# A change to a kernel

A Trainium2 kernel in raw Bass. Each change is traced through the code before it is run; then its result is given, and at the end why.

## The inputs

The reference program's inputs, by name, type and shape:

~~~text
x: float32 [32, 128, 128]
ctx_1024: float32 [32, 77, 128]
mask_BxS2_bk0: bool [32, 77]
L0_attn_qkv_w: float32 [384, 128]
L0_attn_qkv_b: float32 [384]
L0_attn_proj_w: float32 [128, 128]
L0_attn_proj_b: float32 [128]
L0_xattn_rms_scale: float32 [128]
L0_xattn_q_w: float32 [4, 128, 32]
L0_xattn_kv_w: float32 [2, 1, 128, 32]
L0_xattn_out_w: float32 [4, 32, 128]
L0_ffn_clip_x: float32 [1]
L0_ffn_clip_down: float32 [1]
L0_ffn_w_gate: float32 [352, 128]
L0_ffn_w_up: float32 [352, 128]
L0_ffn_w_down: float32 [128, 352]
L1_attn_Wq: float32 [128, 128]
L1_attn_bq: float32 [128]
L1_attn_Wk: float32 [128, 128]
L1_attn_bk: float32 [128]
L1_attn_Wv: float32 [128, 128]
L1_attn_bv: float32 [128]
L1_xattn_ln1_w: float32 [128]
L1_xattn_ln1_b: float32 [128]
L1_xattn_ln2_w: float32 [128]
L1_xattn_ln2_b: float32 [128]
L1_xattn_Wq: float32 [128, 1024]
L1_xattn_Wkv: float32 [128, 2048]
L1_xattn_Wo: float32 [1024, 128]
L1_ffn_attn_mask: bool [512, 512]
L1_ffn_Wg: float32 [128, 16]
L1_ffn_Wq: float32 [16, 128, 64]
L1_ffn_bq: float32 [16, 64]
L1_ffn_Wkv: float32 [16, 128, 128]
L1_ffn_bkv: float32 [16, 128]
L1_ffn_Wo: float32 [16, 64, 128]
L1_ffn_bo: float32 [128]
L1_ffn_ln_g: float32 [128]
L1_ffn_ln_b: float32 [128]
L2_attn_Wq: float32 [128, 128]
L2_attn_Wk: float32 [128, 128]
L2_attn_Wv: float32 [128, 128]
L2_attn_Wo: float32 [128, 128]
L2_attn_bo: float32 [128]
L2_xattn_Wq: float32 [128, 512]
L2_xattn_Wkv: float32 [128, 1024]
L2_xattn_null_kv: float32 [2, 64]
L2_xattn_ln_q_g: float32 [512]
L2_xattn_ln_q_b: float32 [512]
L2_xattn_ln_out_g: float32 [512]
L2_xattn_ln_out_b: float32 [512]
L2_xattn_Wout: float32 [512, 128]
L2_ffn_shared_gate: float32 [256, 128]
L2_ffn_shared_up: float32 [256, 128]
L2_ffn_shared_down: float32 [128, 256]
L2_ffn_gate_w: float32 [8, 128, 256]
L2_ffn_up_w: float32 [8, 128, 256]
L2_ffn_down_w: float32 [8, 256, 128]
L2_ffn_router_w: float32 [8, 128]
L2_ffn_routing_bias: float32 [8]
L3_attn_W_DQ: float32 [128, 32]
L3_attn_b_DQ: float32 [32]
L3_attn_W_UQ: float32 [32, 1024]
L3_attn_b_UQ: float32 [1024]
L3_attn_W_DKV: float32 [128, 32]
L3_attn_b_DKV: float32 [32]
L3_attn_W_UK: float32 [32, 1024]
L3_attn_b_UK: float32 [1024]
L3_attn_W_UV: float32 [32, 1024]
L3_attn_b_UV: float32 [1024]
L3_attn_W_QR: float32 [32, 256]
L3_attn_b_QR: float32 [256]
L3_attn_W_KR: float32 [128, 32]
L3_attn_b_KR: float32 [32]
L3_attn_W_O: float32 [1024, 128]
L3_attn_b_O: float32 [128]
L3_xattn_Wv: float32 [8, 8]
L3_xattn_Wk: float32 [8, 8]
L3_xattn_Wq: float32 [8, 8]
L3_xattn_Wo: float32 [128, 128]
L3_xattn_bo: float32 [128]
L3_ffn_router_w: float32 [8, 128]
L3_ffn_w_gate: float32 [8, 128, 256]
L3_ffn_w_up: float32 [8, 128, 256]
L3_ffn_w_down: float32 [8, 256, 128]
~~~

## The kernel

This version passes the check below. Parts that the changes do not touch are left out, as marked.

~~~python
import numpy as np
from contextlib import ExitStack
import concourse.bass as bass
import concourse.mybir as mybir
F32 = mybir.dt.float32
BF16 = mybir.dt.bfloat16
U8 = mybir.dt.uint8
U32 = mybir.dt.uint32
I32 = mybir.dt.int32
ALU = mybir.AluOpType
ACT = mybir.ActivationFunctionType
AX = mybir.AxisListType
REDUCE_MAX = bass.bass_isa.ReduceOp.max
B, S, D = 32, 128, 128
SC = 77
# ... lines 16 to 19 left out
        self.sem, self.n = scope.semaphore(name), per_step
        scope.signals.append(self)
    def wait(self, eng, t, k):
        eng.wait_ge(self.sem, t * self.n + (k + 1))
    def wait_steps(self, eng, t):
        eng.wait_ge(self.sem, t * self.n + 1)
# ... lines 26 to 29 left out
        self.passed = self.semaphore("waits_passed")
        return self
    def sb(self, name, shape, dt=F32):
        return self.stack.enter_context(self.nc.sbuf_tensor(f"{self.name}_{name}", shape, dt))
    def ps(self, name, shape, dt=F32):
        return self.stack.enter_context(self.nc.psum_tensor(f"{self.name}_{name}", shape, dt))
    def semaphore(self, name):
        sem = self.nc.alloc_semaphore(f"{self.name}_{name}")
        self.sems.append(sem)
        return sem
    def counter(self, name, per_step=1):
        return Signal(self, name, per_step)
    def begin(self):
        for s in self.signals:
            self.nc.gpsimd.sem_inc(s.sem, 1)
        self.signals.clear()
        self.nc.all_engine_barrier()
# ... lines 47 to 51 left out
def settle(eng, passed):
    eng.sem_inc(passed, 1)
# ... lines 54 to 72 left out
        def _(dve):
            dve.wait_ge(made, 4)
            nc.vector.reduce_sum(c["mask8"][:, :], c["head_mask"][:, :, :], axis=AX.X)
    nc.clear_and_free_semaphores([made])
    nc.all_engine_barrier()
def normalize(nc, c, name, src, P, dstT, stages, scale=None, shift=None, token_out=None,
              loads=None):
    G, W = 8, 4
# ... lines 81 to 92 left out
        ps = [sc.ps(f"tp{i}", [128, 512]) for i in range(2)]
# ... lines 94 to 129 left out
            def _(sp):
                if loads:
                    loads["dma"](sp)
# ... lines 133 to 237 left out
def attention(nc, c, name, cfg, load, before):
    with Scope(nc, name) as sc:
        b = load(sc)
        start_loads(sc, b, before)
        H, U, TK = cfg["heads"], cfg["units"], cfg["keys"]
        NB, R = 2, min(4, U)
        LAG = 3
        WLAG = cfg["weigh_lag"]
        HU = H // U
# ... lines 247 to 249 left out
        KC = len(kchunks)
# ... lines 251 to 258 left out
        PT_sb = sc.sb("probs_t", [128, 2, HU, KC, 128])
        OT_sb = sc.sb("heads_out_t", [128, 2, WO // 128, 128])
        Sm = sc.sb("masked_scores", [128, NB, HU, TK]) if masked else None
        S_ps = [sc.ps(f"scores{i}", [128, 512]) for i in range(NB)]
        PT_ps = sc.ps("pt", [128, 512])
        O_ps = [sc.ps(f"o{i}", [128, 512]) for i in range(2)]
        pr_ps = [sc.ps(f"proj{i}", [128, 512]) for i in range(2)]
# ... lines 266 to 271 left out
        scored = sc.counter("scored", U)
        mask_part = sc.counter("mask_part", U)
        maxed = sc.counter("maxed", U)
        exped = sc.counter("exped", U)
        turned = sc.counter("turned", U)
        turned_copied = sc.counter("turned_copied", U)
        weighted = sc.counter("weighted", U)
        inverted = sc.counter("inverted", U)
        divided = sc.counter("divided", U)
        piece_copied = sc.counter("piece_copied", NP)
        out_filled = sc.counter("out_filled")
        biased = sc.counter("biased")
        added = sc.counter("added")
        loaded, nloads = b["loaded"], b["loads"]
# ... lines 286 to 307 left out
        with nc.Block() as block:
# ... lines 309 to 316 left out
                    for dst, src in b["tiles"](t, s):
# ... lines 318 to 342 left out
                    cfg["proj"](b, g, s, pr_ps[g % 2]).then_inc(projected.sem, 1)
# ... lines 344 to 350 left out
                    cfg["scores"](b, u, s, S_ps[u % NB]).then_inc(scored.sem, 1)
# ... lines 352 to 379 left out
                        last = nc.tensor.matmul(out_ps[:, 0:128], OT_sb[:, s, m, :], b["wo"](m),
                                                start=(m == 0), stop=(m == n - 1))
# ... lines 382 to 397 left out
                def before():
                    for g in range(GP):
                        proj(0, 0, g)
                def after():
                    for t, s, u in drain:
                        v = u + WLAG - LAG
                        if v < U:
                            turn(t, v)
                        weigh(t, s, u)
                    output(B - 1, (B - 1) % 2)
                steps(pe, before, slot, after)
            @block.scalar
            def _(act):
# ... lines 411 to 423 left out
                    cfg["copy"](b, g, s, pr_ps[g % 2]).then_inc(proj_copied.sem, 1)
# ... lines 425 to 433 left out
                def copy_piece(t, s, p):
# ... lines 435 to 437 left out
                    nc.scalar.activation(OT_sb[:, s, p * n:p * n + n, :], O_ps[s if NP == 1 else p][:, 0:PW],
                                         ACT.Copy).then_inc(piece_copied.sem, 1)
# ... lines 440 to 454 left out
                def before():
                    for g in range(GP):
                        copy_proj(0, 0, g)
                def after():
                    for old in drain:
                        finish(*old)
                steps(act, before, slot, after)
            @block.vector
            def _(dve):
                if "prepare_dve" in b:
                    b["prepare_dve"](dve)
                def maxima(t, s, u):
                    scored.wait(dve, t, u + 1)
                    if masked:
# ... lines 469 to 474 left out
                        src = Sm[:, u % NB, :, :]
                    else:
                        src = S_ps[u % NB][:, 0:HU * TK].rearrange("p (h k) -> p h k", h=HU)
                    nm = b["columns"](nmax, u) if "columns" in b else nmax[:, u * HU:(u + 1) * HU]
                    nc.vector.tensor_reduce(nm, src, AX.X, ALU.max, negate=True).then_inc(maxed.sem, 1)
                def copy_turned(t, u):
# ... lines 481 to 486 left out
                    else:
                        src = PT_ps[:, :].rearrange("p (h k q) -> p h k q", h=HU, k=KC)
# ... lines 489 to 491 left out
                def divide(t, s, u):
                    exped.wait(dve, t, u + 1)
                    sm = b["columns"](sums[:, s, :], u) if "columns" in b else sums[:, s, u * HU:(u + 1) * HU]
                    nc.vector.reciprocal(rsum[:, u % 2, :], sm).then_inc(inverted.sem, 1)
                    inverted.wait(dve, t, u + 1)
                    nc.vector.tensor_tensor(P_sb[:, u % R, :, :], P_sb[:, u % R, :, :],
                                            rsum[:, u % 2, :].unsqueeze(2).to_broadcast([128, HU, TK]), ALU.mult) \
                        .then_inc(divided.sem, 1)
                def add(t):
                    out_filled.wait(dve, t, 1)
                    if "bo" in b:
                        biased.wait(dve, t, 1)
                    settle(dve, sc.passed)
                    xs = c["x"][:, t, :]
                    nc.vector.tensor_tensor(xs, out_ps[:, 0:128], xs, ALU.add).then_inc(added.sem, 1)
# ... lines 507 to 509 left out
                def slot(t, s, u, first, last):
# ... lines 511 to 517 left out
                    maxima(t, s, u)
                    if post and u == cfg["post_slot"] and not last:
                        do_post(t + 1, 1 - s)
                    if u == U - 1 and not first:
                        add(t - 1)
                def after():
                    for u in (U - 2, U - 1):
                        divide(B - 1, (B - 1) % 2, u)
                    for u in range(U - LAG, U):
                        copy_turned(B - 1, u)
                    add(B - 1)
                steps(dve, (lambda: do_post(0, 0)) if post else (lambda: None), slot, after)
def loader(nc, sc, items, name="loaded"):
    loaded = sc.semaphore(name)
    def dma(sp):
        for dst, src in items:
            sp.dma_start(dst, src, allow_slow_non_contiguous=True).then_inc(loaded, 16)
    return dict(loaded=loaded, loads=len(items), dma=dma)
# ... lines 536 to 610 stand in the diff
    NQK = 128 + SC
    def load(sc):
        wq = sc.sb("wq", [128, 2, 4, 32])
        wk = sc.sb("wk", [128, 2, 4, 32])
        wv = sc.sb("wv", [128, 32])
        wo = sc.sb("wo", [128, 128])
        rms = sc.sb("rms", [128, 2])
        table = sc.sb("rope", [128, 2, NQK])
        cur = sc.sb("tile", [128, 2, NQK])
        raw = sc.sb("raw", [128, 2, NQK])
        turned = sc.sb("rotated", [128, 2, NQK])
        qk = sc.sb("qk_t", [128, 2, NQK])
        v = sc.sb("v", [SC, 2, 32])
# ... lines 624 to 626 left out
        scaled = sc.semaphore("weights_scaled")
        masks = sc.semaphore("masks_ready")
# ... lines 629 to 633 left out
        for half in range(2):
# ... lines 635 to 641 left out
        def prepare_act(act):
            nc.scalar.activation(rms[:, 1:2], rms[:, 0:1], ACT.Copy, bias=1.0).then_inc(scaled, 1)
            act.wait_ge(scaled, 1)
            for w in (wq[:, :, :, :], wk[:, :, :, :], wv[:, :]):
                last = nc.scalar.activation(w, w, ACT.Copy, scale=rms[:, 1:2])
            last.then_inc(scaled, 1)
        def prepare_dve(dve):
            dve.wait_ge(b["loaded"], 16 * b["loads"])
# ... lines 650 to 654 left out
            nc.vector.tensor_tensor(fill[:, :], fill[:, :], keep[:, :], ALU.add).then_inc(masks, 1)
            dve.wait_ge(masks, 3)
        b.update(wq=wq, wk=wk, wv=wv, cur=cur, raw=raw, turned=turned, qk=qk, vb=v, table=table,
                 prepare_act=prepare_act, prepare_dve=prepare_dve, prepared=(scaled, 2),
                 tiles=lambda t, s: [(cur[:, s, 0:128], c["nT"][:, bass.ds(t * 128, 128)]),
                                     (cur[:, s, 128:NQK], c["cT"][:, bass.ds(t * SC, SC)])],
                 mask=lambda t: (MASK_FILL, fill[:, bass.ds(t * SC, SC)]),
                 wo=lambda m: wo[:, :])
        return b
    def proj(b, g, s, bank):
# ... lines 665 to 667 left out
                nc.tensor.matmul(bank[:, o:o + 128], b["wq"][:, i, :, :].rearrange("p n h -> p (n h)"),
                                 b["cur"][:, s, 0:128], start=True, stop=True)
                last = nc.tensor.matmul(bank[:, o + 128:o + NQK], b["wk"][:, i, :, :].rearrange("p n h -> p (n h)"),
                                        b["cur"][:, s, 128:NQK], start=True, stop=True)
            return last
        return nc.tensor.matmul(bank[0:SC, 0:32], b["cur"][:, s, 128:NQK], b["wv"][:, :], start=True, stop=True)
    def copy(b, g, s, bank):
        if g == 0:
            return nc.scalar.activation(b["raw"][:, :, :], bank[:, 0:2 * NQK], ACT.Copy)
        return nc.scalar.activation(b["vb"][:, s, :], bank[0:SC, 0:32], ACT.Copy)
# ... lines 678 to 687 left out
    def scores(b, u, s, bank):
        r = slice(32 * u, 32 * u + 32)
        return nc.tensor.matmul(bank[:, 0:SC], b["qk"][r, s, 0:128], b["qk"][r, s, 128:NQK], start=True, stop=True)
    def weigh(b, h, s, bank, pts):
        return nc.tensor.matmul(bank[32 * h:32 * h + 32, 0:128], b["vb"][:, s, :], pts[0], start=True, stop=True)
# ... lines 693 to 696 left out
def l1_cross_attention(nc, c, T, before):
    H, HD = 16, 64
    NK = SC + 128
    def load(sc):
        wq = sc.sb("wq", [128, 1024])
        wkv = sc.sb("wkv", [128, 2048])
        wo = sc.sb("wo", [128, 8, 128])
        cur = sc.sb("tile", [128, 2, NK])
        q = sc.sb("q_t", [128, 2, 8, 128])
        k = sc.sb("k_t", [128, 2, 8, NK])
# ... lines 707 to 712 left out
        b.update(wq=wq, wkv=wkv, cur=cur, q=q, k=k, vb=v, columns=columns,
                 tiles=lambda t, s: [(cur[:, s, SC:NK], c["nT"][:, bass.ds(t * 128, 128)]),
                                     (cur[:, s, 0:SC], c["cT"][:, bass.ds(t * SC, SC)])],
                 wo=lambda m: wo[:, m, :])
# ... lines 717 to 721 left out
                last = nc.tensor.matmul(bank[:, m * 128:(m + 1) * 128], b["wq"][:, n * 128:(n + 1) * 128],
                                        b["cur"][:, s, SC:NK], start=True, stop=True)
# ... lines 724 to 741 left out
        part, half = (g - 6) // 2, (g - 6) % 2
        p = (SC, 128)[part]
        return nc.scalar.activation(b["vb"][0:p, s, part, half * 512:half * 512 + 512], bank[0:p, :], ACT.Copy)
    def scores(b, u, s, bank):
        r = slice(64 * (u % 2), 64 * (u % 2) + 64)
        for j in range(2):
            m = 2 * (u // 2) + j
            last = nc.tensor.matmul(bank[:, j * NK:(j + 1) * NK], b["q"][r, s, m, :], b["k"][r, s, m, :],
                                    start=True, stop=True)
        return last
    def weigh(b, h, s, bank, pts):
        r, m = 64 * (h % 2), h // 2 % 4
        for kc in range(2):
            last = nc.tensor.matmul(bank[r:r + 64, m * 128:(m + 1) * 128],
                                    b["vb"][0:(SC, 128)[kc], s, kc, h * HD:(h + 1) * HD], pts[kc],
                                    start=(kc == 0), stop=(kc == 1))
        return last
# ... lines 759 to 764 left out
def l3_attention(nc, c, T, before):
    H, DK, DC = 8, 128, 32
    DB = DC + 1
    KR = 64
    scale = float(DK + DC) ** -0.5
    with Scope(nc, "l3_prep") as pre:
# ... lines 771 to 777 left out
        filled, loaded = pre.semaphore("filled"), pre.semaphore("loaded")
        with Scope(nc, "l3_fold") as sc:
            ups = sc.sb("w_up", [DB, 3, H * DK])
            turned_w = sc.sb("w_up_t", [128, 3, H, DB])
            wo = sc.sb("wo", [128, H, 128])
            bo = sc.sb("bo", [1, 128])
            bias_row = sc.sb("bias_row", [1, 128])
            turned, copied, folded = (sc.semaphore(n) for n in ("turned", "copied", "folded"))
# ... lines 786 to 803 left out
            def dma(sp):
                sp.wait_ge(filled, 3)
                for dst, src in items:
                    sp.dma_start(dst, src, allow_slow_non_contiguous=True).then_inc(loaded, 16)
# ... lines 808 to 811 left out
            with nc.Block() as block:
                @block.tensor
                def _(pe):
                    pe.wait_ge(loaded, 16 * len(items))
# ... lines 816 to 831 left out
                    nc.tensor.matmul(b_ps[0:1, 0:128], c["ones"][0:1, 0:1], bo[:, :], start=False, stop=True) \
                        .then_inc(folded, 1)
                    pe.wait_ge(copied, 4)
                    nc.tensor.matmul(b_ps[:, 128:256], c["ones"][0:1, :], bias_row[:, :], start=True, stop=True) \
# ... lines 836 to 848 left out
        def load(sc):
            cur = sc.sb("tile", [128, 2, 128])
            cq = sc.sb("compressed_q", [DB, 128])
            kk = sc.sb("keys", [KR + 32, 2, 128])
            qq = sc.sb("queries", [KR + 32, 2, H, 128])
            v = sc.sb("values", [128, 2, DC])
            return dict(loaded=loaded, loads=len(items), dma=lambda sp: None, cur=cur, cq=cq, kk=kk, qq=qq, vb=v,
                        tiles=lambda t, s: [(cur[:, s, :], c["nT"][:, bass.ds(t * 128, 128)])],
                        wo=lambda m: wg[:, m, :], bo=bg[:, :])
        def proj(b, g, s, bank):
            if g == 0:
                nc.tensor.matmul(bank[0:DB, 0:128], wdq[:, :], b["cur"][:, s, :], start=True, stop=True)
                return nc.tensor.matmul(bank[0:KR + 32, 128:256], wdk[:, :], b["cur"][:, s, :], start=True, stop=True)
# ... lines 862 to 867 left out
        def copy(b, g, s, bank):
# ... lines 869 to 871 left out
            if g < 3:
                h = 4 * (g - 1)
                return nc.scalar.activation(b["qq"][:, s, h:h + 4, :], bank[0:KR + 32, :], ACT.Copy, scale=scale)
            return nc.scalar.activation(b["vb"][:, s, :], bank[:, 0:DC], ACT.Copy)
        def scores(b, u, s, bank):
            for j in range(2):
                last = nc.tensor.matmul(bank[:, j * 128:(j + 1) * 128], b["qq"][:, s, 2 * u + j, :], b["kk"][:, s, :],
                                        start=True, stop=True)
            return last
        def weigh(b, h, s, bank, pts):
            r = 32 * (h % 4)
            return nc.tensor.matmul(bank[r:r + 32, (h // 4) * 128:(h // 4 + 1) * 128], b["vb"][:, s, :], pts[0],
                                    start=True, stop=True)
        attention(nc, c, "l3_attn", dict(weigh_lag=3, heads=H, units=4, v_groups=(3,), keys=128, dv=DC, proj_groups=4, weigh=weigh,
                                         schedule=[[("p", 0)], [("p", 1)], [("p", 2)], [("p", 3), ("o", 0)]],
                                         key_chunks=[(0, 128)], proj=proj, copy=copy, scores=scores, first_feeds=True,
                                         unit_heads=lambda u: [2 * u + j for j in range(2)]), load,
                  lambda b: None)
def l3_cross_attention(nc, c, T, before):
    H, HD = 16, 8
    def load(sc):
# ... lines 893 to 902 stand in the diff
        items = [(wo[:, :], T["L3_xattn_Wo"]), (bo[:, :], row(T["L3_xattn_bo"]).to_broadcast([128, 128]))]
        for i, n in enumerate(("Wq", "Wk", "Wv")):
# ... lines 905 to 911 stand in the diff
                                    pattern=[[-HD, H]], channel_multiplier=1).then_inc(mask_made, 1)
            pool.wait_ge(mask_made, 2)
            nc.gpsimd.affine_select(out=diag[:, :], in_=diag[:, :], compare_op=ALU.is_ge, fill=0.0, base=HD - 1,
                                    pattern=[[HD, H]], channel_multiplier=-1).then_inc(mask_made, 1)
        def prepare_dve(dve):
            dve.wait_ge(mask_made, 3)
            dve.wait_ge(b["loaded"], 16 * b["loads"])
            for i in range(3):
                last = nc.vector.tensor_tensor(w[:, i, :].rearrange("p (h d) -> p h d", h=H),
# ... lines 921 to 954 stand in the diff
        count[0] += 1
        ins.then_inc(part, 1)
        dve.wait_ge(part, count[0])
    def bc(ap):
        return ap.unsqueeze(2).to_broadcast([128, n, m])
    src = val
    for r in range(2):
        then(nc.vector.tensor_reduce(w["top"][:, r, 0:n], src, AX.X, ALU.max))
        then(nc.vector.tensor_tensor(w["eq"], src, bc(w["top"][:, r, 0:n]), ALU.is_equal))
        then(nc.vector.tensor_scalar(w["eq"], w["eq"], -float(m), float(m), ALU.mult, ALU.add))
        then(nc.vector.tensor_tensor(w["eq"], w["eq"], first_of, ALU.add))
        then(nc.vector.tensor_reduce(w["index"][:, r, 0:n], w["eq"], AX.X, ALU.min))
        then(nc.vector.tensor_tensor(w["hot"][r], first_of, bc(w["index"][:, r, 0:n]), ALU.is_equal))
        if r == 0:
            then(nc.vector.tensor_scalar(w["rest"], w["hot"][0], -1.0e38, None, ALU.mult))
            then(nc.vector.tensor_tensor(w["rest"], w["rest"], val, ALU.add))
            src = w["rest"]
    return then
def route_and_mix(nc, c, T, name, E, sigmoid_first, router, bias, experts, before):
    shared = len(experts) > 1
    NE = E + (1 if shared else 0)
    G, N = 4, B // 4
    with Scope(nc, name) as sc:
# ... lines 978 to 981 left out
        cur = sc.sb("tiles", [128, 2, 512])
# ... lines 983 to 995 left out
        start_loads(sc, dict(dma=dma), before)
        with Scope(nc, name + "_route") as rt:
# ... lines 998 to 1000 left out
            w = dict(top=rt.sb("top", [128, 2, B]), index=rt.sb("top_index", [128, 2, B]),
                     eq=rt.sb("eq", [128, B, E])[:, :, :], rest=rt.sb("rest", [128, B, E])[:, :, :],
                     hot=[rt.sb(f"hot{i}", [128, B, E])[:, :, :] for i in range(2)])
# ... lines 1004 to 1008 left out
            index_made, values_ready, top_part, gates_ready, sig_done = (
                rt.semaphore(n) for n in ("index_made", "values_ready", "top_part", "gates_ready", "sig_done"))
            rt.begin()
            with nc.Block() as block:
                @block.gpsimd
                def _(pool):
                    nc.gpsimd.iota(iota_i[:, :, :], pattern=[[0, B], [1, E]], base=0, channel_multiplier=0) \
                        .then_inc(index_made, 1)
                @block.tensor
                def _(pe):
                    pe.wait_ge(rl["loaded"], 16 * rl["loads"])
# ... lines 1020 to 1029 left out
                                    last = nc.tensor.matmul(o, c["ones"][0:1, :], rb[:, :], start=False, stop=True)
                            last.then_inc(routed[s].sem, 1)
                @block.scalar
                def _(act):
                    with act.Fori(0, N // 2) as it:
                        routed[1].wait_steps(act, it)
                        settle(act, rt.passed)
                        nc.scalar.activation(cur[:, 1, :], c["nT"][:, bass.ds((it * 2 + 1) * 512, 512)],
                                             ACT.Copy).then_inc(tile_ready[1].sem, 1)
# ... lines 1039 to 1043 left out
                    if not sigmoid_first:
                        act.wait_ge(gates_ready, 1)
                        nc.scalar.activation(gates[:, :, :], w["top"][:, :, :], ACT.Sigmoid).then_inc(sig_done, 1)
# ... lines 1047 to 1054 left out
                        nc.vector.tensor_copy(cur[:, 0, :], c["nT"][:, bass.ds(it * 1024, 512)]) \
# ... lines 1056 to 1086 left out
        weighted = sc.counter("weighted", NE)
        added = sc.counter("added", NE)
# ... lines 1089 to 1093 left out
        def steps(eng, body, last):
            body(0, 0, True)
            with eng.Fori(0, (N - 2) // 2) as it:
                for s in range(2):
                    body(it * 2 + 1 + s, (1 + s) % 2, False)
            body(N - 1, (N - 1) % 2, False)
            last(N - 1, (N - 1) % 2)
# ... lines 1101 to 1108 left out
                    nc.gpsimd.tensor_copy(cur[:, s, :], c["nT"][:, bass.ds(t * 512, 512)]).then_inc(tile_ready.sem, 1)
# ... lines 1110 to 1155 left out
            def _(act):
                def body(t, s, first):
                    for n in range(2 * NE):
                        hidden_done.wait(act, t, n + 1)
                        two_back(h_done, act, t, n)
                        nc.scalar.activation(SG[:, n % 2, :], gu[n % 2][0][:, :], ACT.Silu).then_inc(silu_done.sem, 1)
                steps(act, body, lambda t, s: None)
# ... lines 1163 to 1195 left out
    scale = float(D) ** -0.5
    with Scope(nc, "l1_attn") as sc:
        w = sc.sb("w", [128, 3, 128])
        bq = sc.sb("bq", [128, 1])
        bk = sc.sb("bk", [128, 1])
        bv = sc.sb("bv", [1, 128])
        bq_s = sc.sb("bq_scaled", [128, 1])
        causal = sc.sb("causal", [128, 128])
        cur = sc.sb("tiles", [128, 2, 512])
        q = sc.sb("q_t", [128, 2, 512])
        k = sc.sb("k_t", [128, 2, 512])
        v = sc.sb("v", [128, 2, G, 128])
        Sm = sc.sb("masked", [128, 2, G, 128])
        P = sc.sb("probs", [128, 2, G, 128])
# ... lines 1210 to 1217 left out
        s_ps, o_ps = sc.ps("s_ps", [128, 512]), sc.ps("o_ps", [128, 512])
        names = ("tile_ready", "qk_done", "v_done", "qk_copied", "scored", "masked", "maxed", "exped", "inverted",
                 "v_scaled", "out_done", "added")
        tile_ready, qk_done, v_done, qk_copied, scored, masked_, maxed, exped, inverted, v_scaled, out_done, added = (
            sc.counter(n) for n in names)
# ... lines 1223 to 1238 left out
                    nc.gpsimd.tensor_copy(cur[:, s, :], c["nT"][:, bass.ds(t * 512, 512)]).then_inc(tile_ready.sem, 1)
# ... lines 1240 to 1316 left out
def l2_attention(nc, c, T, before):
    G, N, H = 4, B // 4, 16
# ... lines 1319 to 1469 left out
def l2_cross_attention(nc, c, T, before):
    H, HD, I = 8, 64, 512
    NK = SC + 1
# ... lines 1473 to 1751 left out
def l0_ffn(nc, c, T, before):
    QMAX, MAGIC = 127.0, 12582912.0
    I = 352
# ... lines 1755 to 1791 left out
            def _(pool):
                pool.wait_ge(scaled, 1)
                nc.gpsimd.partition_all_reduce(amax[:, 0:1], mx[:, 0:1], 128, REDUCE_MAX) \
                    .then_inc(all_max, 1)
            @block.scalar
            def _(act):
                act.wait_ge(b["loaded"], 16 * b["loads"])
                nc.scalar.activation(clip[:, :], clip[:, :], ACT.Sigmoid).then_inc(clipped, 1)
# ... lines 1800 to 1915 left out
            def _(pool):
                pool.wait_ge(scaled, 3)
                nc.gpsimd.partition_all_reduce(amax[:, 1:2], mx[:, 0:1], 128, REDUCE_MAX) \
                    .then_inc(all_max, 1)
# ... lines 1920 to 2050 left out
                def _(sp):
                    sp.dma_start(rows.rearrange("(p s) d -> p s d", s=B), tok[:, :, :]).then_inc(stored, 16)
                    sp.wait_ge(stored, 16)
                @block.gpsimd
                def _(pool):
                    nc.gpsimd.iota(iota_i[:, :, :], pattern=[[0, E], [1, B]], base=0, channel_multiplier=0)
                    nc.gpsimd.iota(base_i[:, :], pattern=[[0, 1]], base=0, channel_multiplier=B).then_inc(index_made, 1)
# ... lines 2058 to 2121 left out
                def _(pool):
                    for e in range(E):
                        for k in range(CAP):
                            nc.gpsimd.indirect_dma_start(
                                out=hg[:, e, k, :], out_offset=None, in_=rows,
                                in_offset=bass.IndirectOffsetOnAxis(ap=idx[:, e, k:k + 1], axis=0)).then_inc(gathered[e // GE], 16)
# ... lines 2128 to 2200 left out
                def _(pe):
                    pe.wait_ge(summed, 4)
                    nc.tensor.transpose(s_ps[:, :], att[:, :, :].rearrange("p n e -> p (n e)"), c["ident"][:, :]) \
                        .then_inc(turned, 1)
                    pe.wait_ge(part, 4)
                    nc.tensor.transpose(p_ps[:, :], pt[:, :], c["ident"][0:64, 0:64]).then_inc(back, 1)
                @block.scalar
                def _(act):
                    act.wait_ge(part, 2)
                    nc.scalar.activation(pt[:, :], s_ps[:, :], ACT.Exp, bias=nm[:, 0:1], scale=scale,
                                         accum_out=ssum[:, 0:1]).then_inc(exped, 1)
# ... lines 2212 to 2252 left out
                def _(sp):
                    sp.wait_ge(scattered, 16 * E * CAP)
                    sp.dma_start(tok[:, :, :], rows.rearrange("(p s) d -> p s d", s=B)).then_inc(fetched, 16)
                    sp.wait_ge(fetched, 16)
# ... lines 2257 to 2328 left out
                def _(dve):
                    gain_and_add(dve, nc.vector, part[0], slice(0, 22))
                @block.gpsimd
                def _(pool):
                    gain_and_add(pool, nc.gpsimd, part[1], slice(22, B))
def program(nc, T, out, stop):
    with ExitStack() as keep:
        def sb(name, shape, dt=F32):
            return keep.enter_context(nc.sbuf_tensor(name, shape, dt))
# ... lines 2338 to 2345 left out
            def _(sp):
                sp.dma_start(c["x"][:, :, :], T["x"].rearrange("b s d -> s b d")).then_inc(inputs_in, 16)
                sp.dma_start(c["ctx"][:, :, :], T["ctx_1024"].rearrange("b s d -> s b d")).then_inc(inputs_in, 16)
                sp.wait_ge(inputs_in, 32)
# ... lines 2350 to 2365 left out
                    def _(sp):
                        b["dma"](sp)
                        sp.wait_ge(b["loaded"], 16 * b["loads"])
# ... lines 2369 to 2394 left out
            def _(sp):
                sp.dma_start(out.rearrange("b s d -> s b d"), c["x"][:, :, :]).then_inc(stored, 16)
                sp.wait_ge(stored, 16)
# ... lines 2398 to 2430 left out
~~~

## The check

Each version is built for the chip and then run in the instruction-level simulator with its race detector on. The run must end, and the outputs must be finite and agree with the reference within bounds. A version can fail by a data race, a semaphore race, a deadlock, NaN or inf, wrong values, a read of memory that it has not written, or a refusal by the build. The simulator fills memory that was never written with NaN and refuses most reads of bytes that still belong to an earlier tile.

## Change 1, to the kernel above

~~~diff
--- before.py
+++ after.py
@@ -536,75 +536,328 @@
 def start_loads(sc, b, before):
     sc.begin()
     before(b)
-def spread_values(nc, v, s, src, keys):
-    for j in range(4):
-        last = nc.scalar.activation(v[0:keys, s, :, j, 8 * j:8 * j + 8],
-                                    src.rearrange("p (u j d) -> p u j d", j=4, d=8)[:, :, j, :], ACT.Copy)
-    return last
-def weigh_small(nc, b, h, s, bank, pts):
-    u, j = h // 4, h % 4
-    return nc.tensor.matmul(bank[32 * u:32 * u + 32, 0:128], b["vb"][:, s, u, j, :], pts[0],
-                            start=(j == 0), stop=(j == 3))
+def row(ap):
+    return ap.rearrange("(a p) -> a p", a=1)
+def column(ap):
+    return ap.rearrange("(p a) -> p a", a=1)
+def narrow_heads(nc, c, name, TK, scale, load, before):
+    J = 4
+    with Scope(nc, name) as sc:
+        b = load(sc)
+        loaded, nloads = b["loaded"], b["loads"]
+        cur = sc.sb("keys_pair", [128, 2, 2 * TK])
+        q = sc.sb("q_t", [128, 4, 128])
+        km = sc.sb("k_t", [128, 2, J, 2 * TK])
+        v = sc.sb("v", [128, 16, 160])
+        own_one = sc.sb("own_one", [128, J, 32])
+        own_row = sc.sb("own_row", [128, 32])
+        pick = sc.sb("minus_own", [128, J, TK])
+        top = sc.sb("top", [128, 2, 4, 32])
+        top_t = sc.sb("top_t", [128, 2, 128])
+        P = sc.sb("probs_t", [TK, 2, 4, J, 128])
+        rden = sc.sb("inverse_sums", [128, 2, 128])
+        OT = sc.sb("heads_out_t", [128, 2, 128])
+        zeroed = sc.semaphore("zeroed")
+        own_summed = sc.semaphore("own_summed")
+        picked = sc.semaphore("picked")
+        first_pool = b.get("prepare_pool")
+        def prepare_pool(pool):
+            nc.gpsimd.memset(v[:, :, :], 0.0)
+            nc.gpsimd.memset(top[:, :, :, :], 0.0)
+            nc.gpsimd.memset(own_one[:, :, :], 0.0).then_inc(zeroed, 1)
+            pool.wait_ge(zeroed, 1)
+            for j in range(J):
+                last = nc.gpsimd.memset(own_one[:, j, 8 * j:8 * j + 8], 1.0)
+            last.then_inc(zeroed, 1)
+            if first_pool:
+                first_pool(pool)
+        b["prepare_pool"] = prepare_pool
+        start_loads(sc, b, before)
+        S_ps = sc.ps("scores", [128, 2, 512])
+        ST_ps = sc.ps("scores_t", [128, 4, 512])
+        pr_ps = sc.ps("proj", [128, 512])
+        o_ps = sc.ps("o", [128, 512])
+        o_at, den_at = o_ps[:, 0:128], o_ps[:, 128:256]
+        top_at, out_at = S_ps[:, 0, 0:128], S_ps[:, 1, 0:128]
+        pair_ready = sc.counter("pair_ready")
+        qk_projected = sc.counter("qk_projected")
+        v_projected = sc.counter("v_projected")
+        q_copied = sc.counter("q_copied")
+        k_copied = sc.counter("k_copied")
+        v_copied = sc.counter("v_copied")
+        scored = sc.counter("scored", 2)
+        maxed = sc.counter("maxed", 2)
+        top_turned = sc.counter("top_turned")
+        top_copied = sc.counter("top_copied")
+        t_scored = sc.counter("t_scored")
+        exped = sc.counter("exped")
+        weighted = sc.counter("weighted")
+        inverted = sc.counter("inverted")
+        divided = sc.counter("divided")
+        out_filled = sc.counter("out_filled")
+        biased = sc.counter("biased")
+        added = sc.counter("added")
+        def has(t, n):
+            return not isinstance(t, int) or 0 <= t + n < B
+        def steps(eng, before, slot, after):
+            before()
+            for i in range(4):
+                slot(i, i, i // 2)
+            with eng.Fori(1, B // 4 - 1) as it:
+                for i in range(4):
+                    slot(it * 4 + i, i, it * 2 + i // 2)
+            for i in range(4):
+                slot(B - 4 + i, i, B // 2 - 2 + i // 2)
+            after()
+        sc.begin()
+        with nc.Block() as block:
+            @block.gpsimd
+            def _(pool):
+                pool.wait_ge(loaded, 16 * nloads)
+                def pair_copy(g, s):
+                    v_projected.wait_steps(pool, g - 1 if not isinstance(g, int) else max(g - 1, 0))
+                    settle(pool, sc.passed)
+                    nc.gpsimd.tensor_copy(cur[:, s, :], b["keys"](g)).then_inc(pair_ready.sem, 1)
+                def slot(t, i, g):
+                    if i % 2 == 0 and has(t, 2):
+                        pair_copy(g + 1, 1 - i // 2)
+                    settle(pool, sc.passed)
+                    nc.gpsimd.tensor_tensor(c["x"][:, t, :], c["x"][:, t, :], b["bo"], ALU.add).then_inc(biased.sem, 1)
+                steps(pool, lambda: pair_copy(0, 0), slot, lambda: None)
+            @block.tensor
+            def _(pe):
+                pe.wait_ge(loaded, 16 * nloads)
+                pe.wait_ge(picked, 1)
+                if "prepared" in b:
+                    pe.wait_ge(b["prepared"][0], b["prepared"][1])
+                def project_qk(g, s):
+                    pair_ready.wait(pe, g, 1)
+                    v_copied.wait_steps(pe, g)
+                    settle(pe, sc.passed)
+                    nc.tensor.matmul(pr_ps[:, 0:256], b["wq"], b["queries"](g), start=True, stop=True)
+                    nc.tensor.matmul(pr_ps[:, 256:256 + 2 * TK], b["wk"], cur[:, s, :], start=True, stop=True) \
+                        .then_inc(qk_projected.sem, 1)
+                def project_v(g, s):
+                    k_copied.wait(pe, g, 1)
+                    settle(pe, sc.passed)
+                    for a in range(2):
+                        last = nc.tensor.matmul(pr_ps[0:TK, a * 128:a * 128 + 128], cur[:, s, a * TK:(a + 1) * TK],
+                                                b["wv"], start=True, stop=True)
+                    last.then_inc(v_projected.sem, 1)
+                def scores(t, i, g, half):
+                    if half == 0:
+                        k_copied.wait(pe, g, 1)
+                        top_copied.wait_steps(pe, t)
+                        added.wait_steps(pe, t - 3 if not isinstance(t, int) else max(t - 3, 0))
+                    else:
+                        maxed.wait(pe, t, 1)
+                    settle(pe, sc.passed)
+                    for a in range(2):
+                        r = slice(64 * half + 32 * a, 64 * half + 32 * a + 32)
+                        last = nc.tensor.matmul(S_ps[:, a, 0:J * TK], q[r, i, :],
+                                                km[r, i // 2, :, i % 2 * TK:i % 2 * TK + TK], start=True, stop=True)
+                    last.then_inc(scored.sem, 1)
+                def turn(t, s):
+                    maxed.wait(pe, t, 2)
+                    settle(pe, sc.passed)
+                    nc.tensor.transpose(top_at, top[:, s, :, :].rearrange("p u r -> p (u r)"), c["ident"][:, :]) \
+                        .then_inc(top_turned.sem, 1)
+                def scores_t(t, i):
+                    top_copied.wait(pe, t, 1)
+                    exped.wait_steps(pe, t)
+                    settle(pe, sc.passed)
+                    for j in range(J):
+                        for u in range(4):
+                            r = slice(32 * u, 32 * u + 32)
+                            nc.tensor.matmul(ST_ps[0:TK, u, j * 128:j * 128 + 128], km[r, i // 2, j, i % 2 * TK:i % 2 * TK + TK], q[r, i, :],
+                                             start=True, stop=False)
+                        for u in range(4):
+                            r = slice(32 * u, 32 * u + 32)
+                            last = nc.tensor.matmul(ST_ps[0:TK, u, j * 128:j * 128 + 128], pick[r, j, :],
+                                                    top_t[r, i % 2, :], start=False, stop=True)
+                    last.then_inc(t_scored.sem, 1)
+                def weigh(t, i, g, half):
+                    if half == 0:
+                        exped.wait(pe, t, 1)
+                        v_copied.wait(pe, g, 1)
+                        divided.wait_steps(pe, t)
+                    settle(pe, sc.passed)
+                    for j in range(J):
+                        for u in range(4):
+                            own = own_one[0:TK, j, :] if half else v[0:TK, 4 * i + u, 32 * j:32 * j + 32]
+                            last = nc.tensor.matmul((o_at, den_at)[half][32 * u:32 * u + 32, :], own,
+                                                    P[:, i % 2, u, j, :], start=(j == 0), stop=(j == 3))
+                    if half == 1:
+                        last.then_inc(weighted.sem, 1)
+                def output(t, s):
+                    divided.wait(pe, t, 1)
+                    settle(pe, sc.passed)
+                    nc.tensor.matmul(out_at, OT[:, s, :], b["wo"], start=True, stop=True).then_inc(out_filled.sem, 1)
+                def slot(t, i, g):
+                    for half in range(2):
+                        if has(t, 1):
+                            scores(t + 1, (i + 1) % 4, g + i % 2, half)
+                        if has(t, -1):
+                            weigh(t - 1, (i - 1) % 4, g - 1 + i % 2, half)
+                    if has(t, 1):
+                        turn(t + 1, 1 - i % 2)
+                    if has(t, -2):
+                        output(t - 2, i % 2)
+                    if has(t, 2 - i % 2):
+                        if i % 2 == 0:
+                            project_qk(g + 1, 1 - i // 2)
+                        else:
+                            project_v(g + 1, 1 - i // 2)
+                    if has(t, 1):
+                        scores_t(t + 1, (i + 1) % 4)
+                def before():
+                    project_qk(0, 0)
+                    project_v(0, 0)
+                    for half in range(2):
+                        scores(0, 0, 0, half)
+                    turn(0, 0)
+                    scores_t(0, 0)
+                def after():
+                    for half in range(2):
+                        weigh(B - 1, 3, B // 2 - 1, half)
+                    output(B - 2, 0)
+                    added.wait_steps(pe, B - 1)
+                    output(B - 1, 1)
+                steps(pe, before, slot, after)
+            @block.scalar
+            def _(act):
+                act.wait_ge(loaded, 16 * nloads)
+                def q_copy(g, s, t):
+                    qk_projected.wait(act, g, 1)
+                    t_scored.wait_steps(act, t)
+                    settle(act, sc.passed)
+                    dst = q[:, 2 * s:2 * s + 2, :].rearrange("p a k -> p (a k)")
+                    if "bq" in b:
+                        i = nc.scalar.activation(dst, pr_ps[:, 0:256], ACT.Identity, bias=b["bq"])
+                    else:
+                        i = nc.scalar.activation(dst, pr_ps[:, 0:256], ACT.Copy)
+                    i.then_inc(q_copied.sem, 1)
+                def exps(t, s):
+                    t_scored.wait(act, t, 1)
+                    if not isinstance(t, int) or t >= 2:
+                        weighted.wait(act, t - 2, 1)
+                    settle(act, sc.passed)
+                    nc.scalar.activation(P[:, s, :, :, :].rearrange("p u j k -> p u (j k)"), ST_ps[0:TK, :, :], ACT.Exp,
+                                         scale=scale).then_inc(exped.sem, 1)
+                def slot(t, i, g):
+                    exps(t, i % 2)
+                    if i % 2 == 0 and has(t, 2):
+                        q_copy(g + 1, 1 - i // 2, t)
+                steps(act, lambda: q_copy(0, 0, 0), slot, lambda: None)
+            @block.vector
+            def _(dve):
+                if "prepare_dve" in b:
+                    b["prepare_dve"](dve)
+                dve.wait_ge(loaded, 16 * nloads)
+                dve.wait_ge(zeroed, 2)
+                nc.vector.reduce_sum(own_row[:, :], c["ident"][:, :].rearrange("p (u r) -> p r u", r=32), axis=AX.X) \
+                    .then_inc(own_summed, 1)
+                dve.wait_ge(own_summed, 1)
+                nc.vector.tensor_scalar(pick[:, :, :], own_row[:, 0:J].unsqueeze(2).to_broadcast([128, J, TK]), -1.0, None,
+                                        ALU.mult).then_inc(picked, 1)
+                def k_copy(g, s, t):
+                    q_copied.wait(dve, g, 1)
+                    t_scored.wait_steps(dve, t)
+                    settle(dve, sc.passed)
+                    own = c["mask8"][:, :].unsqueeze(2).to_broadcast([128, J, 2 * TK])
+                    src = pr_ps[:, 256:256 + 2 * TK].unsqueeze(1).to_broadcast([128, J, 2 * TK])
+                    dst = km[:, s, :, :]
+                    if "bk" in b:
+                        i = nc.vector.scalar_tensor_tensor(out=dst, in0=src, scalar=b["bk"], in1=own, op0=ALU.add,
+                                                           op1=ALU.mult)
+                    else:
+                        i = nc.vector.tensor_tensor(dst, src, own, ALU.mult)
+                    i.then_inc(k_copied.sem, 1)
+                def v_copy(g, s, t):
+                    v_projected.wait(dve, g, 1)
+                    if not isinstance(t, int) or t >= 2:
+                        weighted.wait(dve, t - 2, 1)
+                    settle(dve, sc.passed)
+                    dst = v[0:TK, 8 * s:8 * s + 8, :].rearrange("p a (j x) -> p a j x", x=40)[:, :, :, 0:8]
+                    src = pr_ps[0:TK, 0:256].rearrange("p (a j d) -> p a j d", j=J, d=8)
+                    if "bv" in b:
+                        i = nc.vector.tensor_tensor(dst, src, b["bv"].rearrange("p (a j d) -> p a j d", j=J, d=8),
+                                                    ALU.add)
+                    else:
+                        i = nc.vector.tensor_copy(dst, src)
+                    i.then_inc(v_copied.sem, 1)
+                def maxima(t, s, half):
+                    scored.wait(dve, t, half + 1)
+                    if half == 0 and (not isinstance(t, int) or t >= 2):
+                        top_turned.wait(dve, t - 2, 1)
+                    settle(dve, sc.passed)
+                    nc.vector.tensor_reduce(top[:, s, 2 * half:2 * half + 2, 0:J],
+                                            S_ps[:, :, 0:J * TK].rearrange("p a (j k) -> p a j k", j=J), AX.X, ALU.max) \
+                        .then_inc(maxed.sem, 1)
+                def top_copy(t, s):
+                    top_turned.wait(dve, t, 1)
+                    if not isinstance(t, int) or t >= 2:
+                        t_scored.wait(dve, t - 2, 1)
+                    settle(dve, sc.passed)
+                    nc.vector.tensor_copy(top_t[:, s, :], top_at).then_inc(top_copied.sem, 1)
+                def divide(t, s):
+                    weighted.wait(dve, t, 1)
+                    settle(dve, sc.passed)
+                    nc.vector.reciprocal(rden[:, s, :], den_at).then_inc(inverted.sem, 1)
+                    inverted.wait(dve, t, 1)
+                    if not isinstance(t, int) or t >= 2:
+                        out_filled.wait(dve, t - 2, 1)
+                    settle(dve, sc.passed)
+                    nc.vector.tensor_tensor(OT[:, s, :], o_at, rden[:, s, :], ALU.mult).then_inc(divided.sem, 1)
+                def add(t):
+                    out_filled.wait(dve, t, 1)
+                    biased.wait(dve, t, 1)
+                    settle(dve, sc.passed)
+                    xs = c["x"][:, t, :]
+                    nc.vector.tensor_tensor(xs, out_at, xs, ALU.add).then_inc(added.sem, 1)
+                def slot(t, i, g):
+                    if has(t, 1):
+                        for half in range(2):
+                            maxima(t + 1, 1 - i % 2, half)
+                        top_copy(t + 1, 1 - i % 2)
+                    if has(t, -2):
+                        add(t - 2)
+                    if has(t, -1):
+                        divide(t - 1, 1 - i % 2)
+                    if has(t, 2 - i % 2):
+                        if i % 2 == 0:
+                            k_copy(g + 1, 1 - i // 2, t)
+                        else:
+                            v_copy(g + 1, 1 - i // 2, t)
+                def before():
+                    k_copy(0, 0, 0)
+                    v_copy(0, 0, 0)
+                    for half in range(2):
+                        maxima(0, 0, half)
+                    top_copy(0, 0)
+                def after():
+                    divide(B - 1, 1)
+                    for t in (B - 2, B - 1):
+                        add(t)
+                steps(dve, before, slot, after)
 def l0_attention(nc, c, T, before):
-    H, HD = 16, 8
-    scale = float(HD) ** -0.5
     def load(sc):
         w = sc.sb("wqkv", [128, 384])
         wo = sc.sb("wo", [128, 128])
         bqk = sc.sb("bqk", [128, 2])
-        bv = sc.sb("bv", [1, 128])
+        bv = sc.sb("bv", [128, 2, 128])
         bo = sc.sb("bo", [128, 128])
-        bq_s = sc.sb("bq_scaled", [128, 1])
-        bk_m = sc.sb("bk_masked", [128, 4])
-        cur = sc.sb("tile", [128, 2, 128])
-        q = sc.sb("q_t", [128, 2, 128])
-        km = sc.sb("k_t", [128, 2, 4, 128])
-        v = sc.sb("v", [128, 2, 4, 4, 32])
-        zeroed = sc.semaphore("zeroed")
-        biases = sc.semaphore("biases_ready")
         qb = T["L0_attn_qkv_b"]
         b = loader(nc, sc, [(w[:, :], T["L0_attn_qkv_w"]), (wo[:, :], T["L0_attn_proj_w"]),
                             (bqk[:, :], qb[0:256].rearrange("(a p) -> p a", p=128)),
-                            (bv[:, :], qb[256:384].rearrange("(a p) -> a p", a=1)),
-                            (bo[:, :], T["L0_attn_proj_b"].rearrange("(a p) -> a p", a=1).to_broadcast([128, 128]))])
-        def prepare_act(act):
-            nc.scalar.activation(bq_s[:, :], bqk[:, 0:1], ACT.Copy, scale=scale)
-            nc.scalar.activation(bk_m[:, :], c["mask8"][:, :], ACT.Copy, scale=bqk[:, 1:2]).then_inc(biases, 1)
-            act.wait_ge(biases, 1)
-            act.wait_ge(zeroed, 1)
-        b.update(w=w, bq=bq_s, bk=bk_m, bv=bv, cur=cur, q=q, km=km, vb=v, prepare_act=prepare_act,
-                 tiles=lambda t, s: [(cur[:, s, :], c["nT"][:, bass.ds(t * 128, 128)])],
-                 prepare_pool=lambda pool: nc.gpsimd.memset(v[:, :, :, :, :], 0.0).then_inc(zeroed, 1),
-                 wo=lambda m: wo[:, :], bo=bo[:, :])
+                            (bv[:, 0, :], row(qb[256:384]).to_broadcast([128, 128])),
+                            (bv[:, 1, :], row(qb[256:384]).to_broadcast([128, 128])),
+                            (bo[:, :], row(T["L0_attn_proj_b"]).to_broadcast([128, 128]))])
+        b.update(wq=w[:, 0:128], wk=w[:, 128:256], wv=w[:, 256:384], wo=wo[:, :], bo=bo[:, :],
+                 bq=bqk[:, 0:1], bk=bqk[:, 1:2], bv=bv[:, :, :].rearrange("p a e -> p (a e)"),
+                 queries=lambda g: c["nT"][:, bass.ds(g * 256, 256)], keys=lambda g: c["nT"][:, bass.ds(g * 256, 256)])
         return b
-    def proj(b, g, s, bank):
-        t = b["cur"][:, s, :]
-        if g == 0:
-            for i in range(2):
-                last = nc.tensor.matmul(bank[:, i * 128:(i + 1) * 128], b["w"][:, i * 128:(i + 1) * 128], t,
-                                        start=True, stop=True)
-            return last
-        nc.tensor.matmul(bank[:, 0:128], t, b["w"][:, 256:384], start=True, stop=False)
-        return nc.tensor.matmul(bank[:, 0:128], c["ones"][0:1, :], b["bv"][:, :], start=False, stop=True)
-    def copy(b, g, s, bank):
-        if g == 0:
-            nc.scalar.activation(b["q"][:, s, :], bank[:, 0:128], ACT.Identity, bias=b["bq"][:, 0:1], scale=scale)
-            for j in range(4):
-                last = nc.scalar.activation(b["km"][:, s, j, :], bank[:, 128:256], ACT.Identity,
-                                            bias=b["bk"][:, j:j + 1], scale=c["mask8"][:, j:j + 1])
-            return last
-        return spread_values(nc, b["vb"], s, bank[:, 0:128], 128)
-    def scores(b, u, s, bank):
-        r = slice(32 * u, 32 * u + 32)
-        return nc.tensor.matmul(bank[:, :], b["q"][r, s, :], b["km"][r, s, :, :].rearrange("p j k -> p (j k)"),
-                                start=True, stop=True)
-    attention(nc, c, "l0_attn", dict(weigh_lag=3, heads=H, units=4, v_groups=(1,), schedule=[[("p", 0)], [], [], [("p", 1), ("o", 0)]], keys=128, dv=HD, proj_groups=2, weigh=lambda *a: weigh_small(nc, *a),
-                                     key_chunks=[(0, 128)], proj=proj, copy=copy, scores=scores,
-                                     unit_heads=lambda u: [4 * u + j for j in range(4)]), load, before)
-def row(ap):
-    return ap.rearrange("(a p) -> a p", a=1)
-def column(ap):
-    return ap.rearrange("(p a) -> p a", a=1)
+    narrow_heads(nc, c, "l0_attn", 128, 8.0 ** -0.5, load, before)
 def l0_cross_attention(nc, c, T, before):
     H, HD = 4, 32
     MASK_FILL, UNBOUNDED = -2.3819763e+38, 3.4028234e+38
@@ -893,10 +1146,6 @@
         w = sc.sb("w_heads", [128, 3, 128])
         wo = sc.sb("wo", [128, 128])
         bo = sc.sb("bo", [128, 128])
-        cur = sc.sb("tile", [128, 2, 128 + SC])
-        q = sc.sb("q_t", [128, 2, 128])
-        km = sc.sb("k_t", [128, 2, 4, SC])
-        v = sc.sb("v", [SC, 2, 4, 4, 32])
         w8 = sc.sb("w_rows", [128, 3, HD])
         diag = sc.sb("own_columns", [128, H])
         mask_made, spread = sc.semaphore("mask_made"), sc.semaphore("weights_spread")
@@ -905,7 +1154,6 @@
             items.append((w8[:, i, :], T["L3_xattn_" + n].unsqueeze(0).to_broadcast([H, HD, HD])))
         b = loader(nc, sc, items)
         def prepare_pool(pool):
-            nc.gpsimd.memset(v[:, :, :, :, :], 0.0)
             nc.gpsimd.memset(diag[:, :], 1.0).then_inc(mask_made, 1)
             pool.wait_ge(mask_made, 1)
             nc.gpsimd.affine_select(out=diag[:, :], in_=diag[:, :], compare_op=ALU.is_ge, fill=0.0, base=0,
@@ -921,34 +1169,11 @@
                                                w8[:, i, :].unsqueeze(1).to_broadcast([128, H, HD]),
                                                diag[:, :].unsqueeze(2).to_broadcast([128, H, HD]), ALU.mult)
             last.then_inc(spread, 1)
-        b.update(w=w, cur=cur, q=q, km=km, vb=v, prepare_pool=prepare_pool, prepare_dve=prepare_dve,
-                 prepared=(spread, 1),
-                 tiles=lambda t, s: [(cur[:, s, 0:128], c["nT"][:, bass.ds(t * 128, 128)]),
-                                     (cur[:, s, 128:128 + SC], c["cT"][:, bass.ds(t * SC, SC)])],
-                 wo=lambda m: wo[:, :], bo=bo[:, :])
+        b.update(wq=w[:, 0, :], wk=w[:, 1, :], wv=w[:, 2, :], wo=wo[:, :], bo=bo[:, :], prepare_pool=prepare_pool,
+                 prepare_dve=prepare_dve, prepared=(spread, 1),
+                 queries=lambda g: c["nT"][:, bass.ds(g * 256, 256)], keys=lambda g: c["cT"][:, bass.ds(g * 2 * SC, 2 * SC)])
         return b
-    def proj(b, g, s, bank):
-        tq, tk = b["cur"][:, s, 0:128], b["cur"][:, s, 128:128 + SC]
-        if g == 0:
-            nc.tensor.matmul(bank[:, 0:128], b["w"][:, 0, :], tq, start=True, stop=True)
-            return nc.tensor.matmul(bank[:, 128:128 + SC], b["w"][:, 1, :], tk, start=True, stop=True)
-        return nc.tensor.matmul(bank[0:SC, 0:128], tk, b["w"][:, 2, :], start=True, stop=True)
-    def copy(b, g, s, bank):
-        if g == 0:
-            nc.scalar.activation(b["q"][:, s, :], bank[:, 0:128], ACT.Copy, scale=float(D) ** -0.5)
-            for j in range(4):
-                last = nc.scalar.activation(b["km"][:, s, j, :], bank[:, 128:128 + SC], ACT.Copy,
-                                            scale=c["mask8"][:, j:j + 1])
-            return last
-        return spread_values(nc, b["vb"], s, bank[0:SC, 0:128], SC)
-    def scores(b, u, s, bank):
-        r = slice(32 * u, 32 * u + 32)
-        return nc.tensor.matmul(bank[:, 0:4 * SC], b["q"][r, s, :], b["km"][r, s, :, :].rearrange("p j k -> p (j k)"),
-                                start=True, stop=True)
-    attention(nc, c, "l3_xattn", dict(weigh_lag=3, heads=H, units=4, v_groups=(1,), schedule=[[("p", 0)], [], [], [("p", 1), ("o", 0)]],
-                                       keys=SC, dv=HD, proj_groups=2, weigh=lambda *a: weigh_small(nc, *a),
-                                      key_chunks=[(0, SC)], proj=proj, copy=copy, scores=scores,
-                                      unit_heads=lambda u: [4 * u + j for j in range(4)]), load, before)
+    narrow_heads(nc, c, "l3_xattn", SC, float(D) ** -0.5, load, before)
 def top_two(nc, dve, sc, w, val, n, m, first_of, part):
     count = [0]
     def then(ins):
~~~

### Trace

1. Hunks in order. Hunk 1 removes `spread_values` and `weigh_small`, moves `row` and `column` up, and adds `narrow_heads`: PSUM `S_ps` (2 banks), `ST_ps` (4), `pr_ps`, `o_ps`, about seventeen counters, and SBUF tiles for q, masked keys, spread values, tops and transposed probabilities. `l0_attention` now supplies weights, `bv` as [128, 2, 128], `queries`, `keys`. Hunks 2 to 4 trim `l3_cross_attention` to weights, mask and the same dictionary with TK = 77.

2. PSUM space: 2 + 4 + 1 + 1 = 8 banks, exactly what the Trainium skill's PSUM page gives per partition. The four `sc.ps` calls come after `start_loads`, so the banks of whatever `before` runs need not coexist. The largest SBUF tiles are P 16384, v 10240 and km 8192 bytes, replacing the general scope's buffers. They are now live during `before`, whose total cannot be formed here.

3. Counter arithmetic. `begin` adds 1 to each signal. `wait(t, k)` therefore means steps before t plus k increments of t; `wait_steps(t)` means all of steps 0..t-1. With `maxed` at 2 per step, `maxed.wait(pe, t, 1)` asks 2t+2, which is 2t+1 real increments: half 0. Right.

4. Loop coverage. B = 32: ints 0..3, `Fori(1, 7)` gives 4..27, ints 28..31 with g = 14, 15. Pair g+1 is projected for q/k at even slots with `has(t, 2)` and for v at odd slots with `has(t, 1)`: t=28 and t=29 make pair 15; t=30, 31 make none. At i=3, `scores(t + 1, 0, g + 1, half)` names the next pair. Counts agree on PE, ACT, DVE and Pool.

5. Does the start deadlock? PE `before`: `project_qk(0)` needs `pair_ready`, which Pool makes; ACT q_copy, then DVE k_copy, then `project_v`, DVE v_copy. `scores(0, half 0)`, maxima, half 1, maxima, turn, top_copy, `scores_t(0)`. DVE `before` lists the same order. Slot 0: scores(1), turn(1), `project_qk(1)`, `scores_t(1)`, which needs exps(0); ACT does exps(0) before q_copy(1). It moves.

6. Middle slot t=6, i=2, g=3. PE scores(7,0) needs top_copied through 6 and added through 3; DVE slot 5 did top_copy(6) and add(3). weigh(5,0) needs exped(5), v_copied(2), divided through 4, all by slot 5. turn(7) needs maxima(7), first in DVE slot 6. output(4) needs divided(4), slot 5. DVE add(4) then waits for that output and divide(5) for weigh(5). k_copy(4) waits q_copied(4), after exps(6). No cycle.

7. `S_ps` sharing: bank 0 holds scores and `top_at`, bank 1 scores and `out_at`. Could scores(T) overwrite output(T-4) unread? `added.wait_steps(pe, t - 3 ...)` covers adds through T-4, and output(T-4) was the last one issued. Could output overwrite scores being reduced? turn has just waited `maxed.wait(pe, t, 2)`. While output writes bank 1, top_copy reads bank 0 only.

8. The tail loses those guards: slot 31 has no scores or turn. output(29) waits divided(29); DVE slot 30 issues add(28) before divide(29), so the earlier PSUM read precedes that signal on the strict FIFO vector queue. output(30) likewise follows divide(30), after add(29). For output(31), DVE runs divide(31) before add(30), and here `added.wait_steps(pe, B - 1)` appears. The asymmetric place has its line.

9. Row tiles. The PSUM page warns that different row tiles may not write one bank together. In `scores`, a selects both row strip and bank; half 1 returns to the same banks only after `maxed`. In `scores_t`, strip u always writes bank u, for both key and `pick` matmuls. `weigh` uses full K from partition 0 with column tiles 32u, which may share a bank.

10. Accumulation. `scores_t` opens bank u column block j, adds the pick product, and only then starts j+1: one group open per bank. `weigh` has four groups open in `o_ps`, one per quadrant; the PSUM page calls different quadrants independent. The denominator's start comes after the numerator group is closed, and clears bits, not data.

11. Values. own_row[p, r] is 1 where p % 32 = r, so pick[p, j, k] is -1 on row j of each strip. `top_t` partition 32u+r holds top[q, u, r], giving -max for head 4u+j. Entries r ≥ 4 come from the `top` memset. Exp with `scale` then matches the softmax. Does v's shifted view line up? Data sits at 40j..40j+7; slice 32j..32j+31 sees it at offset 8j. Its neighbours end at 40j-33 and begin at 40j+40, outside.

12. Buffer reuse. q_copy at i=2 writes q 0..1 after t_scored through t-1 (i=1). v_copy at i=3 rewrites v 0..7 after weighted(t-2) (i=1). km follows q's condition. P waits weighted(t-2), OT out_filled(t-2), top top_turned(t-2), top_t t_scored(t-2). cur slot s for pair g waits v_projected through g-2. ST_ps waits exped, pr_ps waits v_copied and k_copied, o_ps waits divided. All close.

13. First reads. v, top and own_one are zeroed in `prepare_pool`; DVE waits `zeroed` 2 and PE waits `picked`, which follows it. The block itself does not call `prepare_pool`; the new function is installed before `start_loads`, and its caller is in left-out lines. Nothing printed shows it dropped. `x` plus `bo` on Pool is fenced by `biased.wait(dve, t, 1)`.

14. Legality. k_copy takes one PSUM tensor and one SBUF tensor; divide and add likewise. Pool touches SBUF only. v_copy's rows fold into a stride-40 pattern since 160 = 4·40. The reduction reads [2, 4, 77] over two banks. Matmul widths reach 512 at most. `queries(g)` is a register-offset moving operand and the 77-wide rhs is three-dimensional against a flat output; the Trainium skill does not state the builder's rule on either.

15. Weighing: no fault was met in order, banks, counts or values. The riskiest new access is `out_at` inside a scores bank, closed by `added.wait_steps(pe, t - 3 ...)` and, at the end, by `added.wait_steps(pe, B - 1)`. Remaining doubt lies with unseen callers, live SBUF during `before`, and operand checks. The forecast is a pass.

Verdict before the run: it passes the check (chance of passing: 75 in 100).

### Result

The version passed the check. It also gave the right result on a Trainium2 chip.

## Why change 1 passed

A near version deadlocked:

~~~text
DeadlockException: Deadlock detected!
simulate(): machine quiescent with 5 timeline(s) still parked — deadlock:
  Core 0: PE waits for DVE, DVE waits for PE.
  The program has branches, so an instruction said to be still to come may never run.
  Core 0: PE is stuck at I-814 (EventSemaphore, just before kernel.py:657): l0_attn_added (Sem122) is 1 and must be >= 2. DVE I-1958 (TensorTensor, kernel.py:817) would add 1, but comes 7 instructions after I-1946, where DVE is stuck; 11 more instructions would add to it.
[cut]
~~~

From that version to this one:

~~~diff
--- before.py
+++ after.py
@@ -649,5 +649,5 @@
                         k_copied.wait(pe, g, 1)
                         top_copied.wait_steps(pe, t)
-                        added.wait_steps(pe, t - 2 if not isinstance(t, int) else max(t - 2, 0))
+                        added.wait_steps(pe, t - 3 if not isinstance(t, int) else max(t - 3, 0))
                     else:
                         maxed.wait(pe, t, 1)
~~~

The riskiest place is the bank that scores and the output projection share: `out_at` is `S_ps[:, 1, 0:128]`. In slot t PE runs `scores(t + 1, ...)` first and `output(t - 2, i % 2)` later. DVE runs both `maxima` of t+1 before `add(t - 2)`. So `scores` must wait for the add that empties the bank, but only for an add already possible.

With `t - 3`, `scores(T)` waits for adds 0 to T-4. The last output issued before it is T-4, from slot T-2, so no unread output is overwritten. DVE's part of that slot finishes without anything from the present one.

With `t - 2` it waits for add T-3. Take T = 3 in slot 2: `wait_steps(pe, 1)` asks for value 2, that is add(0). Output(0) comes later in that PE slot, and add(0) comes after maxima(3) on DVE, which needs these scores. The message shows this: `l0_attn_added` is 1, must be at least 2, and the TensorTensor that would raise it lies 7 instructions behind the point where DVE is stuck, likely the `scored` wait in `maxima`. There are 12 adds in the program: 2 + 4 + 4 + 2, the one named plus 11 more.

The deciding rule, that a wait may not need work queued behind it, comes from the code and the message.

The trace in hindsight. Step 7 with step 6 decided it: the former shows that adds through T-4 suffice, the latter that add(3) is already done in slot 5 when `scores(7)` asks for it. Step 1's "about seventeen counters" is off: eighteen `sc.counter` calls are printed. Step 13 rested on left-out lines for the caller of `prepare_pool`, step 2 left the live SBUF during `before` open, and step 14 left open the operand rules for register-offset and three-dimensional operands. The simulator pass settles these for the build and the simulator; the separate correct run on a Trainium2 chip settles the result there. Step 8's tail guard, `added.wait_steps(pe, B - 1)`, held, but a version without it was not run.

To carry over. When a software-pipelined change lets one PSUM bank serve two products, check that each reuse wait covers the last output already issued and asks for no add whose output is queued behind that wait.
